# A change to a kernel

A Trainium2 kernel in raw Bass. Each change is traced through the code before it is run; then its result is given, and at the end why.

## The inputs

From the reference program:

~~~python
kernel_name = 'mk_xattn_ffn_d1_seqx_r4_a789c2'
~~~

The reference program's inputs, by name, type and shape:

~~~text
x: float32 [4, 512, 256]
ctx_1024: float32 [4, 512, 256]
L0_xattn_Wq: float32 [256, 256]
L0_xattn_bq: float32 [256]
L0_xattn_Wo: float32 [256, 256]
L0_xattn_bo: float32 [256]
L0_ffn_gate_w: float32 [8, 256]
L0_ffn_gate_b: float32 [8]
L0_ffn_w1: float32 [8, 256, 352]
L0_ffn_b1: float32 [8, 352]
L0_ffn_w3: float32 [8, 256, 352]
L0_ffn_b3: float32 [8, 352]
L0_ffn_w2: float32 [8, 352, 256]
L0_ffn_b2: float32 [8, 256]
L0_ffn_sw1: float32 [256, 352]
L0_ffn_sb1: float32 [352]
L0_ffn_sw3: float32 [256, 352]
L0_ffn_sb3: float32 [352]
L0_ffn_sw2: float32 [352, 256]
L0_ffn_sb2: float32 [256]
~~~

## The kernel

This version passes the check below. Parts that the changes do not touch are left out, as marked.

~~~python
from contextlib import ExitStack
import concourse.bass as bass
from concourse import mybir
ALU = mybir.AluOpType
ACT = mybir.ActivationFunctionType
AX_X = mybir.AxisListType.X
F32 = mybir.dt.float32
BF16 = mybir.dt.bfloat16
I32 = mybir.dt.int32
P = 128
EPS = 1e-5
TOP_K = 2
BF16_PAIR_OF_ONES = (1.0 + 127 / 2 ** 16)
def xattn_moe_kernel(nc, x, ctx_in, wq, bq, wo, bo, gate_wt, gate_b, w1, b1, w3, b3, w2, b2,
                     sw1, sb1, sw3, sb3, sw2, sb2, out):
    B, S, D = x.shape
    T = B * S
    NT = T // P
    TB = S // P
    DK = 16
    H = D // DK
    GH = 4
    NG = H // GH
    KC = D // P
    E, _, F = w1.shape
    FC = -(-F // P)
    FL = F - (FC - 1) * P
    MAX_BLOCKS = (T * TOP_K + E * (P - 1)) // P
    REG = T + P
    SPARE = E * REG
    SB = B - 2
    SPARE_BLOCKS = MAX_BLOCKS - T * TOP_K // P
    assert S == 512 and D == 256 and H == 16 and FL % 32 == 0 and FL < P
    SCALE = float(DK) ** -0.5
    x_v = x.rearrange("b (j p) d -> b p j d", p=P)
    ctx_v = ctx_in.rearrange("b (j p) d -> b p j d", p=P)
    out_v = out.rearrange("b (j p) d -> (b j) p d", p=P)
    q_dram = nc.dram_tensor("q_parts", (B, 3 * NG, DK, GH * S), BF16).ap()
    k_dram = nc.dram_tensor("k_parts", (B, 3 * NG, DK, GH * S), BF16).ap()
    xs_dram = nc.dram_tensor("slot_rows", (SPARE + SPARE_BLOCKS * P, D), F32).ap()
    os_dram = nc.dram_tensor("block_results", (MAX_BLOCKS * P, D), F32).ap()
    with ExitStack() as stack:
        def sb(name, shape, dt=F32):
            return stack.enter_context(nc.sbuf_tensor(name, shape, dt))
        def sem(name):
            return stack.enter_context(nc.semaphore(name))
# ... lines 47 to 70 left out
        sw2_sb = sb("sw2_sb", [P, FC, D])
        sb13_sb = sb("sb13_sb", [P, FC, 2])
        gw_sb = sb("gw_sb", [P, KC, E])
        gb_sb = sb("gb_sb", [P, E])
        W13_N, W2_N, B13_N = E * KC * 2 * F, E * FC * D, E * 2 * F
        QK_N, V_N, PR_N, VG_N = NG * GH * S // 2, NT * D, 8 * S, 2 * TB * GH * 32
# ... lines 77 to 89 left out
        PB = [("cst", 2 * TB * D), ("xT", KC * S), ("cT", KC * S), ("kf", KC * S), ("qf", KC * S),
              ("qparts", 3 * KC * S // 2), ("kparts", 3 * KC * S // 2)]
        FB = [("x2T", KC * T), ("sa", 2 * S), ("sz", 2 * S), ("shT", FC * S),
              ("xb", 2 * D), ("eo", 2 * D), ("xbT", 2 * D)]
        EB = [("eh", 2 * F), ("ehT", 2 * FC * P)]
        assert sum(n for _, n in EB) <= KC * SB * S
        work = sb("work", [P, max(sum(n for _, n in PB), sum(n for _, n in FB))])
        def carve(parts):
            at, got = 0, {}
            for name, n in parts:
                got[name] = work[:, at:at + n]
                at += n
            return got
# ... lines 103 to 110 left out
        x2T = fb["x2T"].rearrange("p (b k s) -> p b k s", b=B, k=KC)
        sh_a = fb["sa"].rearrange("p (r s) -> p r s", r=2)
        sh_z = fb["sz"].rearrange("p (r s) -> p r s", r=2)
        sh_hT = fb["shT"].rearrange("p (c s) -> p c s", c=FC)
        xb = fb["xb"].rearrange("p (r d) -> p r d", r=2)
        xbT = fb["xbT"].rearrange("p (r k s) -> p r k s", r=2, k=KC)
# ... lines 117 to 134 left out
        ones_b = sb("ones_b", [P, P], BF16)
        cum = sb("cum", [P, NT + 1, E])
        iota_e = sb("iota_e", [P, E])
        iota_n = sb("iota_n", [P, MAX_BLOCKS])
# ... lines 139 to 144 left out
        blkrow = sb("blkrow", [P, MAX_BLOCKS], I32)
        fill = sb("fill", [P, E], I32)
        cmpc = sb("cmpc", [P, E, NT])
        nblk = sb("nblk", [P, E])
# ... lines 149 to 157 left out
        ps = stack.enter_context(nc.psum_tensor("ps", [P, 8, 512], F32))
# ... lines 159 to 218 left out
        s_slots = sem("s_slots")
        s_fill = sem("s_fill")
        s_blk = sem("s_blk")
        s_place = sem("s_place")
        s_scat = sem("s_scat")
        s_up1 = sem("s_up1")
        s_a1 = sem("s_a1")
        s_z1 = sem("s_z1")
        s_h1 = sem("s_h1")
        s_dn1 = sem("s_dn1")
        s_y1 = sem("s_y1")
# ... lines 230 to 239 left out
        s_o = sem("s_o")
        s_oe = sem("s_oe")
        s_os = [sem(f"s_os{r}") for r in range(2)]
        s_g = [sem(f"s_g{r}") for r in range(4)]
        s_fin = sem("s_fin")
        s_out = sem("s_out")
        def loop(eng, lo, hi, body):
            with eng.Fori(lo, hi) as i:
                body(i)
        def pairs(eng, n, body):
            with eng.Fori(0, n // 2) as r:
                for par in range(2):
                    body(2 * r + par, par, r)
        SR = 7 * DK
        PRE = 2 * GH * TB + 1
        PER = NG * (GH * TB + 1)
        RING, BR, BS2, BPV = 4, 0, 4, 7
        S2_BANK = [n % 3 for n in range(GH * TB - 1)] + [1]
        def s2_before(n):
            m = n - 1
            while S2_BANK[m % (GH * TB)] != S2_BANK[n]:
                m -= 1
            return m
        def ring_base(b):
            return PRE + PER + (PER + TB) * (b - 1) if not isinstance(b, int) or b else PRE
        def step_units(g, with_wo, with_s1, with_m):
            units = []
            for t in range(TB):
                s1 = [("s1", t * TB + c) for c in range(TB)] if with_s1 else []
                m = [("m", 0)] if t == 1 and with_m else []
                units += s1[:1] + m + s1[1:]
                if g == 1 and with_wo:
                    units.append(("wo", t))
            return units
        def kinds(b, g):
            first, last = isinstance(b, int) and b == 0, isinstance(b, int) and b == B - 1
            return not first, not (last and g >= NG - 2), not (last and g == NG - 1)
        def batch_units(b):
            at, offs = 0, []
            for g in range(NG):
                offs.append(at)
                at += len(step_units(g, *kinds(b, g)))
            return offs, at
        def bank_of(b, k):
            return (ring_base(b if isinstance(b, int) and b == 0 else 1) + k) % RING
        RING_END = ring_base(B - 1) + batch_units(B - 1)[1]
        block = stack.enter_context(nc.Block())
        @block.sync
        def _(sp):
            sp.dma_start(bq_sb[:, :], bq.rearrange("(k p) -> p k", p=P)).then_inc(s_bq, 16)
            def load(b, r, n):
                if n:
                    sp.wait_ge(s_cTp, 2 * (b - 1))
                sp.dma_start(cst[:, r, :, :], ctx_v[b]).then_inc(s_c[r], 16)
# ... lines 294 to 315 left out
            for n, bias in enumerate((sb1, sb3)):
                sp.dma_start(sb13_sb[:, 0:FC - 1, n], bias[0:(FC - 1) * P].rearrange("(c p) -> p c", p=P)).then_inc(s_sw, 16)
                sp.dma_start(sb13_sb[0:FL, FC - 1, n:n + 1], bias[(FC - 1) * P:F].rearrange("(p a) -> p a", a=1)).then_inc(s_sw, 16)
            sp.dma_start(gw_sb[:, :, :], gate_wt.rearrange("(k p) e -> p k e", p=P)).then_inc(s_sw, 16)
            sp.dma_start(gb_sb[:, :], gate_b.rearrange("(a e) -> a e", a=1).to_broadcast([P, E])).then_inc(s_sw, 16)
            sp.dma_start(xs_dram[SPARE:SPARE + SPARE_BLOCKS * P, :].rearrange("(n p) d -> p n d", p=P),
                         zrow[:, :].rearrange("p (a d) -> p a d", a=1).to_broadcast([P, SPARE_BLOCKS, D])).then_inc(s_zero, 16)
            def parts_out(b, par, r):
                for ready, parts, dram, s in ((s_ks, kparts, k_dram, s_kd), (s_qs, qparts, q_dram, s_qd)):
                    sp.wait_ge(ready, b + 2)
                    sp.dma_start(dram[b].rearrange("(n g) d (h s) -> (g d h) n s", g=NG // KC, s=S),
                                 parts.rearrange("p t k s -> p (t k) s")).then_inc(s, 16)
            def stacks(b, g):
                qd, kd = (dram[b].rearrange("(t g) d s -> g t d s", g=NG)[g] for dram in (q_dram, k_dram))
                for part in range(2):
                    rows = slice(3 * DK * part, 3 * DK * (part + 1))
                    sp.dma_start(q_st[rows, g, :, :].rearrange("p h s -> p (h s)"),
                                 qd[part:part + 1].to_broadcast([3, DK, GH * S])).then_inc(s_st[g], 16)
                    sp.dma_start(k_st[rows, g, :, :].rearrange("p h s -> p (h s)"), kd).then_inc(s_st[g], 16)
                rows = slice(6 * DK, 7 * DK)
                sp.dma_start(q_st[rows, g, :, :].rearrange("p h s -> p (h s)"), qd[2]).then_inc(s_st[g], 16)
                sp.dma_start(k_st[rows, g, :, :].rearrange("p h s -> p (h s)"), kd[0]).then_inc(s_st[g], 16)
            parts_out(0, 0, 0)
            load(2, 0, 1)
# ... lines 340 to 351 left out
            def mrow(b, g, unit):
                sp.wait_ge(s_rc, RING + unit + 1)
                for part in range(2):
                    sp.dma_start(q_st[SR + part:SR + part + 1, g, :, :],
                                 mT[GH * TB * part:GH * TB * (part + 1), :]).then_inc(s_mrow[g], 16)
            mrow(0, 0, GH * TB)
            def steps(b):
                last = isinstance(b, int) and b == B - 1
                offs, _ = batch_units(b)
                for g in range(NG):
                    i = NG * b + g
                    if not (last and g == NG - 1):
                        mrow(b if g < NG - 1 else b + 1, (g + 1) % NG,
                             ring_base(b) + offs[g] + step_units(g, *kinds(b, g)).index(("m", 0)))
                    if not last:
                        sp.wait_ge(s_s2, GH * TB * (i + 1))
                        stacks(b + 1, g)
# ... lines 369 to 379 left out
            for n, bias in enumerate((b1, b3)):
                sp.dma_start(b13_sb[:, :, n * F:n * F + F],
                             bias.rearrange("(a e) f -> a e f", a=1).to_broadcast([P, E, F])).then_inc(s_ew, 16)
            sp.wait_ge(s_fill, 1)
            for e in range(E):
                behind = sp.value_load(fill[0:1, e:e + 1], min_val=0, max_val=SPARE - P)
                sp.dma_start(xs_dram[bass.ds(behind, P), :], zrow[:, :]).then_inc(s_zero, 16)
            def first_slot(n):
                return sp.value_load(blkrow[0:1, bass.ds(n, 1)], min_val=0, max_val=SPARE + (SPARE_BLOCKS - 1) * P)
            def rows_in(n, par, at):
                sp.wait_ge(s_xbp, n + 1)
                sp.dma_start(xb[:, par, :], xs_dram[bass.ds(at, P), :]).then_inc(s_xb[par], 16)
            def results_out(n, par):
                sp.wait_ge(s_oe, n + 3)
                sp.dma_start(os_dram.rearrange("(n p) d -> n p d", p=P)[n], e_o[:, par, :]).then_inc(s_os[par], 16)
            AHEAD = 4
# ... lines 396 to 401 left out
            def blocks(n, par, r):
                rows_in(n + AHEAD, par, first_slot(n + AHEAD))
                results_out(n, par)
            NP = (MAX_BLOCKS - AHEAD) // 2 * 2
# ... lines 406 to 415 left out
        def _(pool):
            chain = [0]
            def link(ins):
                chain[0] += 1
                ins.then_inc(s_pool, 1)
                pool.wait_ge(s_pool, chain[0])
# ... lines 422 to 426 left out
            for m in (ident, ident_b):
                pool.affine_select(out=m[:, :], in_=m[:, :], compare_op=ALU.not_equal, fill=1.0, base=0,
                                   pattern=[[-1, P]], channel_multiplier=1).then_inc(s_const, 1)
            pool.affine_select(out=tri[:, :], in_=tri[:, :], compare_op=ALU.is_gt, fill=0.0, base=0,
                               pattern=[[1, P]], channel_multiplier=-1).then_inc(s_const, 1)
            pool.memset(ones_b[:, :], 1.0).then_inc(s_const, 1)
# ... lines 433 to 441 left out
            def split(b):
                pool.wait_ge(s_kc, 2 * b + 1)
                pool.wait_ge(s_vp, 2 * b + 4)
                pool.tensor_tensor(kf[:, :, :], kf[:, :, :], kparts[:, 0, :, :], ALU.subtract).then_inc(s_kr, 1)
                pool.wait_ge(s_kc, 2 * b + 2)
                pool.tensor_tensor(kparts[:, 2, :, :], kf[:, :, :], kparts[:, 1, :, :], ALU.subtract).then_inc(s_ks, 1)
            for b in range(B):
                split(b)
            def v_group(b, g):
                i = NG * b + g
                if i >= 2:
                    pool.wait_ge(s_pv, TB * (i - 1) + 2)
                pool.tensor_copy(v_grp[:, g % 2, :, :, 0:DK],
                                 v_all[:, TB * b:TB * b + TB, g, :, :].rearrange("p j d h -> p j h d")).then_inc(s_vg, 1)
# ... lines 456 to 460 left out
            for b in range(B):
                pool.tensor_tensor(xres[:, TB * b:TB * b + TB, :], xres[:, TB * b:TB * b + TB, :],
                                   bo_sb[:, :].rearrange("p (a d) -> p a d", a=1).to_broadcast([P, TB, D]),
                                   ALU.add).then_inc(s_xbo, 1)
            def scale(i):
                g = i % NG
                pool.wait_ge(s_rsum, i + 1)
                if g % 2 == 0 and i >= 2:
                    pool.wait_ge(s_norm, i // 2)
                pool.tensor_tensor(tB[:, :, DK * (g % 2):DK * (g % 2) + DK], tA[:, :, 0:DK],
                                   rsum[:, :].rearrange("p (a b) -> p a b", b=1).to_broadcast([P, S // 32, DK]),
                                   ALU.mult).then_inc(s_scale, 1)
# ... lines 473 to 495 left out
        def _(act):
# ... lines 497 to 501 left out
            def rstd_guess(n, lo=0, hi=TB):
                act.wait_ge(s_var, n + 1)
                act.activation(lnv[:, lo:hi], var[:, lo:hi], ACT.Ln).then_inc(s_act, 1)
                act.wait_ge(s_act, n + 2)
                act.activation(y0[:, lo:hi], lnv[:, lo:hi], ACT.Exp, scale=-0.5).then_inc(s_y0, 1)
            def ctx_evac(b):
                act.wait_ge(s_kp, 2 * b + 2)
                for c in range(KC):
                    act.wait_ge(s_cTp, 2 * b + c + 1)
                    act.activation(cT[:, c, :], ps[:, 2 + c, :], ACT.Copy).then_inc(s_cT, 1)
            def tokens_evac(b):
                act.wait_ge(s_qp, 2 * b + 2)
                for c in range(KC):
                    act.wait_ge(s_xTp, 2 * b + c + 1)
                    act.activation(xT[:, c, :], ps[:, c, :], ACT.Copy).then_inc(s_xT, 1)
            def k_evac(b):
                act.wait_ge(s_vp, 2 * b + 2)
                act.wait_ge(s_ks, b + 1)
                for c in range(KC):
                    act.wait_ge(s_kp, 2 * b + c + 3)
                    act.activation(kf[:, c, :], ps[:, 6 + c, :], ACT.Identity, bias=bq_sb[:, c:c + 1]).then_inc(s_kf, 1)
            def q_evac(b):
                act.wait_ge(s_qs, b + 1)
                for c in range(KC):
                    act.wait_ge(s_qp, 2 * b + c + 3)
                    act.activation(qf[:, c, :], ps[:, 4 + c, :], ACT.Identity, bias=bqs_sb[:, c:c + 1],
                                   scale=SCALE).then_inc(s_qf, 1)
            def evac(b):
                tokens_evac(b)
                ctx_evac(b)
                k_evac(b)
                q_evac(b)
# ... lines 534 to 541 left out
            def exps(i):
                for t in range(TB):
                    act.wait_ge(s_pv, TB * i + t + 1)
                    for j in range(GH):
                        n = GH * t + j
                        act.wait_ge(s_s2, GH * TB * i + n + 1)
                        act.activation(probs[:, GH * (t % 2) + j, :], ps[:, BS2 + S2_BANK[n], :],
                                       ACT.Exp).then_inc(s_exp, 1)
# ... lines 550 to 552 left out
            def exps_and_guess(b):
                for g in range(NG):
                    exps(NG * b + g)
                    if g == 2:
                        rstd_guess(1 + b)
            loop(act, 1, B, exps_and_guess)
            def x2T_evac(b, bank):
                for c in range(KC):
                    act.wait_ge(s_gTp, 2 * b + c + 1)
                    act.activation(x2T[:, b, c, :], ps[:, bank + c, :], ACT.Copy).then_inc(s_gT, 1)
            def exp_logits(part, lo, hi):
                act.wait_ge(s_lsh, part + 1)
                act.activation(lex[:, lo:hi, :], lsh[:, lo:hi, :], ACT.Exp).then_inc(s_lex, 1)
            def sh_first(b, c):
                rows = P if c < FC - 1 else FL
                act.wait_ge(s_up1, FC * b + c + 1)
                act.activation(sh_a[0:rows, c % 2, :], ps[0:rows, 2 * (c % 2), :], ACT.Identity,
                               bias=sb13_sb[0:rows, c, 0:1]).then_inc(s_a1, 1)
            def sh_silu(b, c):
                rows = P if c < FC - 1 else FL
                act.wait_ge(s_z1, FC * b + c + 1)
                if c == 0:
                    act.wait_ge(s_dn1, 4 * b + 4)
                act.activation(sh_hT[0:rows, c, :], sh_z[0:rows, c % 2, :], ACT.Silu).then_inc(s_h1, 1)
            def shared(b):
                sh_first(b, 0)
                sh_first(b, 1)
                sh_silu(b, 0)
                sh_first(b, 2)
                sh_silu(b, 1)
                sh_silu(b, 2)
            exp_logits(0, 0, NT - TB)
            sh_first(0, 0)
            rstd_guess(1 + B)
            sh_first(0, 1)
            sh_silu(0, 0)
            sh_first(0, 2)
            sh_silu(0, 1)
            x2T_evac(B - 1, 4)
            sh_silu(0, 2)
            exp_logits(1, NT - TB, NT)
            for b in range(1, SB):
                shared(b)
            def x_evac(n, par):
                act.wait_ge(s_xbp, n + 3)
                act.wait_ge(s_up, n + 1)
                act.activation(xbT[:, par, :, :], ps[:, 0, 0:D].rearrange("p (k s) -> p k s", k=KC),
                               ACT.Copy).then_inc(s_xbe, 1)
            def h_make(n, par):
                act.wait_ge(s_z, n + 1)
                act.wait_ge(s_hp, n + 1)
                act.activation(e_h[:, par, :], e_z[:, par, :], ACT.Silu).then_inc(s_h, 1)
            def h_evac(n, par):
                act.wait_ge(s_hp, n + 3)
                act.wait_ge(s_o, n + 1)
                act.activation(e_hT[:, par, 0:FC - 1, :],
                               ps[:, 5, 0:(FC - 1) * P].rearrange("p (c s) -> p c s", c=FC - 1), ACT.Copy)
                act.activation(e_hT[0:FL, par, FC - 1, :], ps[0:FL, 5, (FC - 1) * P:FC * P], ACT.Copy).then_inc(s_hT, 1)
# ... lines 611 to 613 left out
            def blocks(n, par, r):
                h_evac(n, par)
                x_evac(n + 2, par)
                h_make(n + 1, 1 - par)
            NP = (MAX_BLOCKS - 2) // 2 * 2
            pairs(act, NP, blocks)
            for n in range(NP, MAX_BLOCKS):
                h_evac(n, n % 2)
                if n + 2 < MAX_BLOCKS:
                    x_evac(n + 2, n % 2)
                if n + 1 < MAX_BLOCKS:
                    h_make(n + 1, 1 - n % 2)
            for b in range(SB, B):
                shared(b)
        @block.vector
        def _(dve):
            for s, n in ((s_v, 2), (s_qs, 1), (s_rc, RING), (s_pvc, 1), (s_y1, 1), (s_upc, 2), (s_oe, 2)):
                dve.sem_inc(s, n)
            N_LN = 2 * TB + 4
            LN_X1 = 2 * NT + 8
            def norm_stats(at, tile, n=TB, first=0):
                for j in range(first, n):
                    dve.bn_stats(stats[:, at + j, :], xres[:, tile + j, :]).then_inc(s_ln, 1)
            def norm_means(at=0, n=TB):
                for j in range(at, at + n):
                    dve.bn_aggr(mv[:, j, :], stats[:, j, :]).then_inc(s_ln, 1)
            def norm_var(done, at=0, n=TB):
                dve.wait_ge(s_ln, done)
                dve.tensor_scalar_add(var[:, at:at + n], mv[:, at:at + n, 1], EPS).then_inc(s_var, 1)
            def norm_rstd(done, guess, at=0, n=TB):
                js = slice(at, at + n)
                dve.wait_ge(s_y0, guess + 1)
                dve.wait_ge(s_var, guess + 1)
                dve.tensor_tensor(newt[:, js], y0[:, js], y0[:, js], ALU.mult).then_inc(s_ln, 1)
                dve.wait_ge(s_ln, done + 1)
                dve.tensor_tensor(newt[:, js], newt[:, js], var[:, js], ALU.mult).then_inc(s_ln, 1)
                dve.wait_ge(s_ln, done + 2)
                dve.tensor_scalar(newt[:, js], newt[:, js], -0.5, 1.5, ALU.mult, ALU.add).then_inc(s_ln, 1)
                dve.wait_ge(s_ln, done + 3)
                dve.tensor_tensor(rstd[:, js], newt[:, js], y0[:, js], ALU.mult).then_inc(s_ln, 1)
            def norm_apply(done, at, tile):
                dve.wait_ge(s_ln, done)
                for j in range(TB):
                    ins = dve.tensor_scalar(xn[:, tile + j, :], xres[:, tile + j, :], mv[:, at + j, 0:1],
                                            rstd[:, at + j:at + j + 1], ALU.subtract, ALU.mult)
                ins.then_inc(s_xn, 1)
# ... lines 660 to 677 left out
            def project(b):
                dve.wait_ge(s_kf, 2 * b + 4)
                dve.wait_ge(s_kd, 16 * (b + 1))
                dve.tensor_copy(kparts[:, 0, :, :], kf[:, :, :]).then_inc(s_kc, 1)
                for half in range(2):
                    dve.wait_ge(s_vp, 2 * b + half + 3)
                    dve.tensor_copy(v_all[:, bass.ds(TB * b + 2 * half, 2), :, :, :].rearrange("p j g d h -> p (j g d h)"),
                                    ps[:, 2 + half, :]).then_inc(s_v, 1)
                c0 = 3 * b
                dve.wait_ge(s_qf, 2 * b + 4)
# ... lines 688 to 703 left out
            def scores_tile(n, bank, u, par):
                dve.wait_ge(s_rp, n + 1)
                dve.tensor_reduce(nmax[:, par, u:u + 1], ps[:, BR + bank, :], AX_X, ALU.max, negate=True).then_inc(s_rc, 1)
            def max_first(par, units_done):
                dve.wait_ge(s_rc, RING + units_done)
                dve.tensor_copy(mparts[:, 0, :], nmax[:, par, :]).then_inc(s_dve, 1)
            def max_second(par, c0):
                dve.wait_ge(s_dve, c0 + 1)
                dve.tensor_tensor(mparts[:, 1, :], nmax[:, par, :], mparts[:, 0, :], ALU.subtract).then_inc(s_mp, 1)
            def max_rows(n, bank):
                dve.wait_ge(s_rp, n + 1)
                dve.tensor_copy(mT[:, :], ps[0:2 * GH * TB, BR + bank, 0:P // 2].bitcast(BF16)).then_inc(s_rc, 1)
            def outputs_copy(i):
                dve.wait_ge(s_pv, 2 + TB * i + TB)
                if not (isinstance(i, int) and i == 0):
                    dve.wait_ge(s_scale, i)
                dve.transpose(tA[:, :, :].rearrange("p a b -> p (a b)"), ps[:, BPV, :]).then_inc(s_pvc, 1)
            def outputs_rsum(i):
                dve.wait_ge(s_pvc, i + 2)
                dve.reciprocal(rsum[:, :], tA[:, :, DK]).then_inc(s_rsum, 1)
            def outputs_back(i, g):
                if g % 2:
                    dve.wait_ge(s_scale, i + 1)
                    dve.transpose(aT[:, g // 2, :], tB[:, :, :].rearrange("p a b -> p (a b)")).then_inc(s_norm, 1)
            def normalise(i, g):
                outputs_copy(i)
                outputs_rsum(i)
                outputs_back(i, g)
            def x_one(n, bank, tile, k):
                dve.wait_ge(s_rp, n + 1)
                dve.tensor_tensor(xres[:, tile, :], ps[:, BR + bank, 0:D], xres[:, tile, :], ALU.add).then_inc(s_rc, 1)
            for n in range(2):
                for u in range(GH * TB):
# ... lines 737 to 743 left out
            STATS_AT = [0, 3, 6, 7]
# ... lines 745 to 807 left out
            def x2T_copy(b):
                for k in range(KC):
                    dve.wait_ge(s_gTp, KC * b + k + 1)
                    dve.tensor_copy(x2T[:, b, k, :], ps[:, k, :]).then_inc(s_gT, 1)
            def logits(lo, hi, bank):
                dve.wait_ge(s_gp, hi)
                dve.tensor_copy(lg[:, TB * lo:TB * hi, :],
                                ps[:, bank, 0:TB * E * (hi - lo)].rearrange("p (j e) -> p j e", e=E)).then_inc(s_gl, 1)
            def sh_product(b, c):
                n = FC * b + c
                rows = P if c < FC - 1 else FL
                dve.wait_ge(s_a1, n + 1)
                if n >= 2:
                    dve.wait_ge(s_h1, n - 1)
                dve.scalar_tensor_tensor(sh_z[0:rows, c % 2, :], ps[0:rows, 2 * (c % 2) + 1, :],
                                         sb13_sb[0:rows, c, 1:2], sh_a[0:rows, c % 2, :],
                                         ALU.add, ALU.mult).then_inc(s_z1, 1)
            def sh_add(b, half):
                tile = TB * b + 2 * half
                dve.wait_ge(s_dn1, 4 * b + 2 * half + 6)
                dve.tensor_tensor(xres[:, tile:tile + 2, :],
                                  ps[:, 6 + half, :].rearrange("p (j d) -> p j d", j=2),
                                  xres[:, tile:tile + 2, :], ALU.add).then_inc(s_y1, 1)
            def link(ins):
                c[0] += 1
                ins.then_inc(s_dve, 1)
                dve.wait_ge(s_dve, c[0])
            def over_e(v, n):
                return v.rearrange("p (j a) -> p j a", a=1).to_broadcast([P, n, E])
            def over_j(v, n):
                return v.rearrange("p (a e) -> p a e", a=1).to_broadcast([P, n, E])
            def shift_logits(lo, hi):
                n, js = hi - lo, slice(lo, hi)
                link(dve.reduce_max(rt1[:, js], lg[:, js, :], axis=AX_X))
                dve.tensor_tensor(lsh[:, js, :], lg[:, js, :], over_e(rt1[:, js], n), ALU.subtract).then_inc(s_lsh, 1)
            def choose(part, lo, hi):
# ... lines 844 to 847 left out
                link(dve.tensor_tensor(sco[:, js, :], lex[:, js, :], over_e(rt2[:, js], n), ALU.mult))
                link(dve.tensor_tensor(bia[:, js, :], sco[:, js, :], over_j(gb_sb[:, :], n), ALU.add))
                for k in range(TOP_K):
                    link(dve.reduce_max(rt1[:, js], bia[:, js, :], axis=AX_X))
# ... lines 852 to 855 left out
                    if k + 1 < TOP_K:
                        link(dve.scalar_tensor_tensor(bia[:, js, :], oneh[:, k, js, :], -3.0e38, bia[:, js, :],
                                                      ALU.mult, ALU.add))
                dve.tensor_tensor(selb[:, js, :], oneh[:, 0, js, :], oneh[:, 1, js, :], ALU.add).then_inc(s_sel, 1)
            def weights(lo, hi):
                js = slice(lo, hi)
                for k in range(TOP_K):
                    link(dve.tensor_tensor(cand[:, js, :], sco[:, js, :], oneh[:, k, js, :], ALU.mult))
                    link(dve.reduce_sum(rw[:, k, js], cand[:, js, :], axis=AX_X))
            def places():
                link(dve.scalar_tensor_tensor(shift[:, :], bend[:, 0:E], float(P), iota_r[:, :], ALU.mult, ALU.subtract))
                link(dve.tensor_tensor(cand[:, :, :], cnt[:, 0, :, :], cum[:, 0:NT, :], ALU.add))
                link(dve.tensor_tensor(cand[:, :, :], cand[:, :, :], over_j(shift[:, :], NT), ALU.add))
                for k in range(TOP_K):
                    link(dve.tensor_tensor(lsh[:, :, :], cand[:, :, :], oneh[:, k, :, :], ALU.mult))
                    link(dve.reduce_sum(slotf[:, k, :], lsh[:, :, :], axis=AX_X))
                dve.tensor_copy(place[:, :, :], slotf[:, :, :]).then_inc(s_place, 1)
            def take_counts(part, lo, hi):
                dve.wait_ge(s_cnt, part + 1)
                n = hi - lo
                dve.tensor_copy(cnt[:, :, lo:hi, :], ps[:, 7, 0:2 * n * E].rearrange(
                    "p (a j e) -> p a j e", a=2, j=n)).then_inc(s_cntc, 1)
                dve.wait_ge(s_cntc, part + 1)
            def slots(lo, hi):
                js = slice(lo, hi)
                for j in range(lo, hi):
                    link(dve.tensor_tensor(cum[:, j + 1, :], cnt[:, 1, j, :], cum[:, j, :], ALU.add))
                link(dve.tensor_tensor(cand[:, js, :], cnt[:, 0, js, :], cum[:, js, :], ALU.add))
                for k in range(TOP_K):
                    link(dve.tensor_tensor(lsh[:, js, :], cand[:, js, :], oneh[:, k, js, :], ALU.mult))
                    link(dve.reduce_sum(slotf[:, k, js], lsh[:, js, :], axis=AX_X))
                dve.tensor_copy(slot[:, :, js], slotf[:, :, js]).then_inc(s_slots, 1)
            def block_table():
                dve.tensor_copy(fill[:, :], cum[:, NT, :]).then_inc(s_fill, 1)
                link(dve.tensor_tensor(total[:, :], cum[:, NT, :], cum[:, 0, :], ALU.subtract))
                link(dve.tensor_tensor(cmpc[:, :, :],
                                       total[:, :].rearrange("p (e a) -> p e a", a=1).to_broadcast([P, E, NT]),
                                       iota_c[:, :].rearrange("p (a n) -> p a n", a=1).to_broadcast([P, E, NT]), ALU.is_gt))
                link(dve.reduce_sum(nblk[:, :], cmpc[:, :, :], axis=AX_X))
                link(dve.tensor_scalar(skip[:, :], nblk[:, :], -float(P), float(REG), ALU.mult, ALU.add))
                for e in range(E):
                    link(dve.tensor_tensor(bend[:, e + 1:e + 2], bend[:, e:e + 1], nblk[:, e:e + 1], ALU.add))
                link(dve.tensor_tensor(cmpn[:, :, :],
                                       iota_n[:, :].rearrange("p (n a) -> p n a", a=1).to_broadcast([P, MAX_BLOCKS, E]),
                                       bend[:, 1:E + 1].rearrange("p (a e) -> p a e", a=1).to_broadcast([P, MAX_BLOCKS, E]),
                                       ALU.is_ge))
                link(dve.reduce_sum(blkf[:, :], cmpn[:, :, :], axis=AX_X))
                link(dve.tensor_scalar_min(blkf[:, :], blkf[:, :], float(E - 1)))
                link(dve.tensor_copy(blk[:, :], blkf[:, :]))
                link(dve.tensor_tensor(cmpn[:, :, :], cmpn[:, :, :],
                                       skip[:, :].rearrange("p (a e) -> p a e", a=1).to_broadcast([P, MAX_BLOCKS, E]),
                                       ALU.mult))
                link(dve.reduce_sum(rowf[:, :], cmpn[:, :, :], axis=AX_X))
                link(dve.scalar_tensor_tensor(rowf[:, :], iota_n[:, :], float(P), rowf[:, :], ALU.mult, ALU.add))
                dve.tensor_copy(blkrow[:, :], rowf[:, :]).then_inc(s_blk, 1)
            steps(0)
# ... lines 912 to 919 left out
            normalise(NG * B - 1, NG - 1)
            link(dve.memset(sh_hT[96:128, FC - 1, :], 1.0))
            link(dve.memset(bend[:, 0:1], 0.0))
            link(dve.tensor_copy(cum[:, 0, :], iota_r[:, :]))
            dve.wait_ge(s_sw, 16 * 11)
            choose(0, 0, NT - TB)
            sh_product(0, 0)
            for half in range(2):
                tile = NT - TB + 2 * half
                dve.wait_ge(s_lastp, half + 1)
                dve.tensor_tensor(xres[:, tile:tile + 2, :], ps[:, 4 + half, :].rearrange("p (j d) -> p j d", j=2),
                                  xres[:, tile:tile + 2, :], ALU.add).then_inc(s_lastx, 1)
            dve.wait_ge(s_lastx, 2)
            last = LN_X1 + N_LN * (B - 1)
# ... lines 934 to 940 left out
            norm_apply(last + N_LN, 0, NT - TB)
            sh_product(0, 1)
            sh_product(0, 2)
            logits(B - 1, B, 4)
            dve.wait_ge(s_gl, 2)
            shift_logits(NT - TB, NT)
            choose(1, NT - TB, NT)
            sh_add(0, 0)
            sh_add(0, 1)
            sh_product(1, 0)
            sh_product(1, 1)
            take_counts(1, NT - TB, NT)
            slots(NT - TB, NT)
            sh_product(1, 2)
            block_table()
            sh_add(1, 0)
            sh_add(1, 1)
            weights(0, NT)
            places()
            dve.wait_ge(s_up1, FC * SB)
            link(dve.memset(e_hT[96:128, :, FC - 1, :], 1.0))
            dve.wait_ge(s_h1, FC * SB)
            A3 = c[0]
            dve.wait_ge(s_ew, 16 * (3 * E + 4))
            def blocks(n, par):
                ex = dve.value_load(blk[0:1, bass.ds(n, 1)], min_val=0, max_val=E - 1)
                dve.wait_ge(s_upa, n + 1)
                if not isinstance(n, int) or n:
                    dve.wait_ge(s_z, n)
                dve.tensor_tensor(e_a[:, :], ps[:, 1 + 2 * par, 0:F], b13_sb[:, ex, 0:F], ALU.add).then_inc(s_dve, 1)
                dve.wait_ge(s_up, n + 3)
                dve.tensor_tensor(e_c[:, :], ps[:, 2 + 2 * par, 0:F], b13_sb[:, ex, F:2 * F], ALU.add).then_inc(s_upc, 1)
                dve.wait_ge(s_dve, A3 + 1 + n)
                dve.wait_ge(s_upc, n + 3)
                dve.wait_ge(s_h, n + 1)
                dve.tensor_tensor(e_z[:, par, :], e_a[:, :], e_c[:, :], ALU.mult).then_inc(s_z, 1)
            def results(n, par, r):
                dve.wait_ge(s_o, n + 3)
                dve.wait_ge(s_os[par], 16 * r + 16)
                dve.tensor_copy(e_o[:, par, :], ps[:, 6 + par, 0:D]).then_inc(s_oe, 1)
            blocks(0, 0)
            def pair(n, par, r):
                blocks(n + 1, 1 - par)
                results(n, par, r)
            NP = (MAX_BLOCKS - 1) // 2 * 2
# ... lines 986 to 990 left out
            A4 = A3 + MAX_BLOCKS
            def combine(j):
                dve.wait_ge(s_g[j % 4], 32 * (j // 4) + 32)
                dve.scalar_tensor_tensor(xres[:, j, :], gath[:, j % 4, 0, :], rw[:, 0, j:j + 1], xres[:, j, :],
                                         ALU.mult, ALU.add).then_inc(s_dve, 1)
                dve.wait_ge(s_dve, A4 + j + 1)
                dve.scalar_tensor_tensor(xres[:, j, :], gath[:, j % 4, 1, :], rw[:, 1, j:j + 1], xres[:, j, :],
                                         ALU.mult, ALU.add).then_inc(s_fin, 1)
            product, add = sh_product, sh_add
            between = {0: [(product, SB, 0)], 2: [(product, SB, 1)], 4: [(product, SB, 2)],
                       6: [(add, SB, 0)], 7: [(add, SB, 1)],
                       8: [(product, SB + 1, 0)], 10: [(product, SB + 1, 1)], 11: [(product, SB + 1, 2)],
                       12: [(add, SB + 1, 0)], 14: [(add, SB + 1, 1)]}
            for j in range(NT):
                for step, b, part in between.get(j, []):
                    step(b, part)
                if j >= TB * SB and j % 2 == 0:
                    dve.wait_ge(s_y1, 1 + j // 2 + 1)
                combine(j)
        @block.tensor
        def _(pe):
            for s, n in ((s_kp, 2), (s_qp, 2), (s_vp, 2), (s_pv, 2), (s_dn1, 4), (s_xbp, 2),
# ... lines 1013 to 1016 left out
                def ctx_transpose():
                    pe.wait_ge(s_c[par], 16 * r + 16)
                    pe.wait_ge(s_v, 2 * b + 2)
                    for c in range(KC):
                        for j in range(TB):
                            ins = pe.transpose(ps[:, 2 + c, P * j:P * j + P], cst[:, par, j, P * c:P * c + P], ident[:, :])
                        ins.then_inc(s_cTp, 1)
                def tokens_transpose():
                    pe.wait_ge(s_xn, b + 1)
                    pe.wait_ge(s_xT, 2 * b + 2)
                    for c in range(KC):
                        for j in range(TB):
                            ins = pe.transpose(ps[:, c, P * j:P * j + P], xn_tile(b, j, c), ident[:, :])
                        ins.then_inc(s_xTp, 1)
                def k_product():
                    pe.wait_ge(s_cT, 2 * b + 4)
                    pe.wait_ge(s_kf, 2 * b + 2)
                    for c in range(KC):
                        for k in range(KC):
                            ins = pe.matmul(ps[:, 6 + c, :], wq_sb[:, k, P * c:P * c + P], cT[:, k, :],
                                            start=(k == 0), stop=(k == KC - 1))
                        ins.then_inc(s_kp, 1)
# ... lines 1039 to 1061 left out
            def xn_tile(b, j, c):
                return xn[:, TB * b + j, P * c:P * c + P]
# ... lines 1064 to 1068 left out
            def scores_for_max(n, bank, slot_, u):
                j, c = u // TB, u % TB
                pe.wait_ge(s_rc, n + 1)
                pe.matmul(ps[:, BR + bank, :], q_st[0:SR, slot_, j, P * c:P * c + P], k_st[0:SR, slot_, j, :],
                          start=True, stop=True).then_inc(s_rp, 1)
            def maxima(n, bank, i):
                pe.wait_ge(s_rc, n + 1)
                pe.wait_ge(s_mp, i + 1)
                pe.transpose(ps[0:2 * GH * TB, BR + bank, 0:P // 2].bitcast(BF16),
                             mparts[:, :, :].rearrange("p a b -> p (a b)"), ident_b[:, :]).then_inc(s_rp, 1)
            def out_projection(n, bank, j):
                pe.wait_ge(s_rc, n + 1)
                for g in range(NG // 2):
                    ins = pe.matmul(ps[:, BR + bank, 0:D], aT[:, g, P * j:P * j + P], wo_sb[:, g, :],
                                    start=(g == 0), stop=(g == NG // 2 - 1))
                ins.then_inc(s_rp, 1)
            def weighted_sum(i, g, t):
                pe.wait_ge(s_exp, 4 + GH * (TB * i + t + 1))
                if t == 0:
                    pe.wait_ge(s_pvc, i + 1)
                    pe.wait_ge(s_vg, i + 1)
                for j in range(GH):
                    ins = pe.matmul(ps[32 * j:32 * j + 32, BPV, :], v_grp[:, g % 2, t, j, :],
                                    probs[:, 4 * (t % 2) + j, :], start=(t == 0), stop=(t == TB - 1))
                ins.then_inc(s_pv, 1)
# ... lines 1094 to 1100 left out
            def router_transpose(b, bank):
                pe.wait_ge(s_xn, B + b + 1)
                pe.wait_ge(s_gT, 2 * b + 2)
                for c in range(KC):
                    for j in range(TB):
                        ins = pe.transpose(ps[:, bank + c, P * j:P * j + P], xn_tile(b, j, c), ident[:, :])
                    ins.then_inc(s_gTp, 1)
            def router_product(b, bank):
                pe.wait_ge(s_gT, 2 * b + 4)
                for j in range(TB):
                    at = E * (TB * b + j if b < B - 1 else j)
                    for k in range(KC):
                        ins = pe.matmul(ps[:, bank, at:at + E], x2T[:, b, k, P * j:P * j + P], gw_sb[:, k, :],
                                        start=(k == 0), stop=(k == KC - 1))
                ins.then_inc(s_gp, 1)
            ROUTER_AT = {(2, 2): [(router_transpose, 0, 0)],
# ... lines 1117 to 1162 left out
            pe.wait_ge(s_exp, 4 + GH * TB * NG * B)
            def counts(part, lo, hi):
                pe.wait_ge(s_sel, part + 1)
                pe.wait_ge(s_y1, 2 * part + 1)
                sel = selb[:, lo:hi, :].rearrange("p j e -> p (j e)")
                n = (hi - lo) * E
                pe.matmul(ps[:, 7, 0:n], tri[:, :], sel, start=True, stop=True)
                pe.matmul(ps[:, 7, n:2 * n], ones_b[:, :], sel, start=True, stop=True).then_inc(s_cnt, 1)
            def sh_up(b, c):
                n = FC * b + c
                rows = P if c < FC - 1 else FL
                if n >= 2:
                    pe.wait_ge(s_z1, n - 1)
                for half in range(2):
                    for k in range(KC):
                        ins = pe.matmul(ps[0:rows, 2 * (c % 2) + half, :],
                                        sw13_sb[:, k, F * half + P * c:F * half + P * c + rows],
                                        x2T[:, b, k, :], start=(k == 0), stop=(k == KC - 1))
                ins.then_inc(s_up1, 1)
            def sh_down(b):
                pe.wait_ge(s_h1, FC * b + FC)
                pe.wait_ge(s_y1, 2 * b + 1)
                for j in range(TB):
                    for c in range(FC):
                        rows = P if c < FC - 1 else FL + 1
                        ins = pe.matmul(ps[:, 6 + j // 2, D * (j % 2):D * (j % 2) + D], sh_hT[0:rows, c, P * j:P * j + P],
                                        sw2_sb[0:rows, c, :], start=(c == 0), stop=(c == FC - 1))
                    ins.then_inc(s_dn1, 1)
            sh_up(0, 0)
            pe.wait_ge(s_norm, NG // 2 * B)
            for j in range(TB):
# ... lines 1194 to 1199 left out
            pe.wait_ge(s_pvc, 1 + NG * B)
            counts(0, 0, NT - TB)
            sh_up(0, 1)
            sh_up(0, 2)
            pe.wait_ge(s_lastx, 2)
            router_transpose(B - 1, 4)
            router_product(B - 1, 4)
            pe.wait_ge(s_cntc, 1)
            sh_down(0)
            sh_up(1, 0)
            sh_up(1, 1)
            counts(1, NT - TB, NT)
            sh_up(1, 2)
            pe.wait_ge(s_cntc, 2)
            sh_down(1)
            pe.wait_ge(s_ew, 16 * (3 * E + 4))
            pe.wait_ge(s_blk, 1)
            pe.wait_ge(s_gl, 2)
            pe.wait_ge(s_y1, 1 + 2 * SB)
            pe.wait_ge(s_z1, FC * SB)
            def expert_of(n):
                return pe.value_load(blk[0:1, bass.ds(n, 1)], min_val=0, max_val=E - 1)
            def x_transpose(n, par, r):
                pe.wait_ge(s_xb[par], 16 * r + 16)
                pe.wait_ge(s_xbe, n + 1)
                for k in range(KC):
                    ins = pe.transpose(ps[:, 0, P * k:P * k + P], xb[:, par, P * k:P * k + P], ident[:, :])
                ins.then_inc(s_xbp, 1)
            def up(n, par, half, ex):
                if half == 0:
                    pe.wait_ge(s_xbe, n + 2)
                    pe.wait_ge(s_upc, n + 1)
                for k in range(KC):
                    ins = pe.matmul(ps[:, 1 + 2 * par + half, 0:F], xbT[:, par, k, :],
                                    w13_sb[:, ex, k, F * half:F * half + F], start=(k == 0), stop=(k == KC - 1))
                ins.then_inc((s_upa, s_up)[half], 1)
            def h_transpose(n, par):
                pe.wait_ge(s_h, n + 3)
                pe.wait_ge(s_hT, n + 1)
                for c in range(FC):
                    rows = P if c < FC - 1 else FL
                    ins = pe.transpose(ps[0:rows, 5, P * c:P * c + P], e_h[:, par, P * c:P * c + rows], ident[:, :])
                ins.then_inc(s_hp, 1)
            def down(n, par, ex):
                pe.wait_ge(s_hT, n + 2)
                pe.wait_ge(s_oe, n + 1)
                for c in range(FC):
                    rows = P if c < FC - 1 else FL + 1
                    ins = pe.matmul(ps[:, 6 + par, 0:D], e_hT[0:rows, par, c, :], w2_sb[0:rows, ex, c, :],
                                    start=(c == 0), stop=(c == FC - 1))
                ins.then_inc(s_o, 1)
            def step(n, par, r):
                if not isinstance(n, int) or n + 1 < MAX_BLOCKS:
                    ex_next = expert_of(n + 1)
                    up(n + 1, 1 - par, 0, ex_next)
                h_transpose(n, par)
                if not isinstance(n, int) or n + 2 < MAX_BLOCKS:
                    x_transpose(n + 2, par, r + 1)
                if not isinstance(n, int) or n + 1 < MAX_BLOCKS:
                    up(n + 1, 1 - par, 1, ex_next)
                down(n, par, expert_of(n))
            x_transpose(0, 0, 0)
            x_transpose(1, 1, 0)
            ex_first = expert_of(0)
            up(0, 0, 0, ex_first)
            up(0, 0, 1, ex_first)
            NP = (MAX_BLOCKS - 2) // 2 * 2
            pairs(pe, NP, step)
            for n in range(NP, MAX_BLOCKS):
                step(n, n % 2, n // 2)
            pe.wait_ge(s_xbe, 1 + MAX_BLOCKS)
            pe.wait_ge(s_upc, 2 + MAX_BLOCKS)
            for b in range(SB, B):
                for c in range(FC):
                    sh_up(b, c)
                pe.wait_ge(s_oe, 2 + MAX_BLOCKS)
                sh_down(b)
_NAMES = ["x", "ctx_1024", "L0_xattn_Wq", "L0_xattn_bq", "L0_xattn_Wo", "L0_xattn_bo", "L0_ffn_gate_w",
          "L0_ffn_gate_b", "L0_ffn_w1", "L0_ffn_b1", "L0_ffn_w3", "L0_ffn_b3", "L0_ffn_w2", "L0_ffn_b2",
          "L0_ffn_sw1", "L0_ffn_sb1", "L0_ffn_sw3", "L0_ffn_sb3", "L0_ffn_sw2", "L0_ffn_sb2"]
def kernel(**inputs):
    import numpy as _np
    import concourse.bacc as _bacc
    from concourse import mybir as _mybir
    from concourse.bass_utils import run_bass_kernel_spmd as _run
    nc = _bacc.Bacc("TRN2", target_bir_lowering=False, num_devices=1)
    arrays, args = {}, []
    for name in _NAMES:
# ... lines 1288 to 1294 left out
        args.append(nc.dram_tensor(f"in_{name}", a.shape, _mybir.dt.from_np(a.dtype), kind="ExternalInput").ap())
    shape = inputs["x"].shape
    out = nc.dram_tensor("out_x", shape, _mybir.dt.float32, kind="ExternalOutput").ap()
# ... lines 1298 to 1301 left out
~~~

## The check

Each version is built for the chip and then run in the instruction-level simulator with its race detector on. The run must end, and the outputs must be finite and agree with the reference within bounds. A version can fail by a data race, a semaphore race, a deadlock, NaN or inf, wrong values, a read of memory that it has not written, or a refusal by the build. The simulator fills memory that was never written with NaN and refuses most reads of bytes that still belong to an earlier tile.

## Change 1, to the kernel above

~~~diff
--- before.py
+++ after.py
@@ -29,6 +29,7 @@
     REG = T + P
     SPARE = E * REG
     SB = B - 2
+    EARLY = 2
     SPARE_BLOCKS = MAX_BLOCKS - T * TOP_K // P
     assert S == 512 and D == 256 and H == 16 and FL % 32 == 0 and FL < P
     SCALE = float(DK) ** -0.5
@@ -593,6 +594,10 @@
             exp_logits(1, NT - TB, NT)
             for b in range(1, SB):
                 shared(b)
+            for c in range(EARLY):
+                sh_first(SB, c)
+            for c in range(EARLY):
+                sh_silu(SB, c)
             def x_evac(n, par):
                 act.wait_ge(s_xbp, n + 3)
                 act.wait_ge(s_up, n + 1)
@@ -623,7 +628,10 @@
                     x_evac(n + 2, n % 2)
                 if n + 1 < MAX_BLOCKS:
                     h_make(n + 1, 1 - n % 2)
-            for b in range(SB, B):
+            for c in range(EARLY, FC):
+                sh_first(SB, c)
+                sh_silu(SB, c)
+            for b in range(SB + 1, B):
                 shared(b)
         @block.vector
         def _(dve):
@@ -886,7 +894,6 @@
                     link(dve.reduce_sum(slotf[:, k, js], lsh[:, js, :], axis=AX_X))
                 dve.tensor_copy(slot[:, :, js], slotf[:, :, js]).then_inc(s_slots, 1)
             def block_table():
-                dve.tensor_copy(fill[:, :], cum[:, NT, :]).then_inc(s_fill, 1)
                 link(dve.tensor_tensor(total[:, :], cum[:, NT, :], cum[:, 0, :], ALU.subtract))
                 link(dve.tensor_tensor(cmpc[:, :, :],
                                        total[:, :].rearrange("p (e a) -> p e a", a=1).to_broadcast([P, E, NT]),
@@ -948,18 +955,21 @@
             sh_add(0, 0)
             sh_add(0, 1)
             sh_product(1, 0)
-            sh_product(1, 1)
             take_counts(1, NT - TB, NT)
             slots(NT - TB, NT)
+            dve.tensor_copy(fill[:, :], cum[:, NT, :]).then_inc(s_fill, 1)
+            sh_product(1, 1)
             sh_product(1, 2)
             block_table()
             sh_add(1, 0)
             sh_add(1, 1)
+            for ch in range(EARLY):
+                sh_product(SB, ch)
             weights(0, NT)
             places()
             dve.wait_ge(s_up1, FC * SB)
             link(dve.memset(e_hT[96:128, :, FC - 1, :], 1.0))
-            dve.wait_ge(s_h1, FC * SB)
+            dve.wait_ge(s_h1, FC * SB + EARLY)
             A3 = c[0]
             dve.wait_ge(s_ew, 16 * (3 * E + 4))
             def blocks(n, par):
@@ -997,10 +1007,9 @@
                 dve.scalar_tensor_tensor(xres[:, j, :], gath[:, j % 4, 1, :], rw[:, 1, j:j + 1], xres[:, j, :],
                                          ALU.mult, ALU.add).then_inc(s_fin, 1)
             product, add = sh_product, sh_add
-            between = {0: [(product, SB, 0)], 2: [(product, SB, 1)], 4: [(product, SB, 2)],
-                       6: [(add, SB, 0)], 7: [(add, SB, 1)],
-                       8: [(product, SB + 1, 0)], 10: [(product, SB + 1, 1)], 11: [(product, SB + 1, 2)],
-                       12: [(add, SB + 1, 0)], 14: [(add, SB + 1, 1)]}
+            between = {0: [(product, SB, EARLY)], 2: [(product, SB + 1, 0)], 4: [(add, SB, 0), (add, SB, 1)],
+                       6: [(product, SB + 1, 1)], 8: [(product, SB + 1, 2)],
+                       10: [(add, SB + 1, 0)], 11: [(add, SB + 1, 1)]}
             for j in range(NT):
                 for step, b, part in between.get(j, []):
                     step(b, part)
@@ -1207,16 +1216,18 @@
             pe.wait_ge(s_cntc, 1)
             sh_down(0)
             sh_up(1, 0)
+            counts(1, NT - TB, NT)
             sh_up(1, 1)
-            counts(1, NT - TB, NT)
             sh_up(1, 2)
             pe.wait_ge(s_cntc, 2)
             sh_down(1)
+            for c in range(EARLY):
+                sh_up(SB, c)
             pe.wait_ge(s_ew, 16 * (3 * E + 4))
             pe.wait_ge(s_blk, 1)
             pe.wait_ge(s_gl, 2)
             pe.wait_ge(s_y1, 1 + 2 * SB)
-            pe.wait_ge(s_z1, FC * SB)
+            pe.wait_ge(s_z1, FC * SB + EARLY)
             def expert_of(n):
                 return pe.value_load(blk[0:1, bass.ds(n, 1)], min_val=0, max_val=E - 1)
             def x_transpose(n, par, r):
@@ -1269,11 +1280,14 @@
                 step(n, n % 2, n // 2)
             pe.wait_ge(s_xbe, 1 + MAX_BLOCKS)
             pe.wait_ge(s_upc, 2 + MAX_BLOCKS)
-            for b in range(SB, B):
-                for c in range(FC):
-                    sh_up(b, c)
-                pe.wait_ge(s_oe, 2 + MAX_BLOCKS)
-                sh_down(b)
+            for c in range(EARLY, FC):
+                sh_up(SB, c)
+            sh_up(SB + 1, 0)
+            pe.wait_ge(s_oe, 2 + MAX_BLOCKS)
+            sh_down(SB)
+            for c in range(1, FC):
+                sh_up(SB + 1, c)
+            sh_down(SB + 1)
 _NAMES = ["x", "ctx_1024", "L0_xattn_Wq", "L0_xattn_bq", "L0_xattn_Wo", "L0_xattn_bo", "L0_ffn_gate_w",
           "L0_ffn_gate_b", "L0_ffn_w1", "L0_ffn_b1", "L0_ffn_w3", "L0_ffn_b3", "L0_ffn_w2", "L0_ffn_b2",
           "L0_ffn_sw1", "L0_ffn_sb1", "L0_ffn_sw3", "L0_ffn_sb3", "L0_ffn_sw2", "L0_ffn_sb2"]
~~~

### Trace

1. The hunks, in the diff's order.
 - The constant `EARLY = 2`.
 - ACT, before the expert blocks: `sh_first(SB, 0..1)`, then `sh_silu(SB, 0..1)`. These touch sh_a, sh_z, sh_hT, s_up1, s_a1, s_z1, s_h1 and PSUM banks 0 and 2.
 - ACT, after the blocks: `sh_first/sh_silu(SB, c)` for c from EARLY, then `shared` from SB + 1.
 - DVE: the fill copy leaves `block_table` and goes right after `slots`; `sh_product(1, 1)` goes after it; `sh_product(SB, 0..1)` is added after `sh_add(1, 1)`; the s_h1 wait rises by EARLY.
 - DVE: the `between` table is rewritten.
 - PE: `counts(1, ...)` (bank 7) goes before `sh_up(1, 1)`; `sh_up(SB, 0..1)` is added after `sh_down(1)`; the s_z1 wait rises by EARLY.
 - PE tail: new order `sh_up(SB, 2)`, `sh_up(SB+1, 0)`, `sh_down(SB)`, `sh_up(SB+1, 1..2)`, `sh_down(SB+1)`.

2. Sizes. `shared` handles c = 0, 1, 2, so FC = 3. The old `between` table serves tiles 8 to 15 through SB and SB + 1 with TB = 4, so NT = 16, B = 4, SB = 2. The index n = FC*b + c is 6, 7, 8 for batch 2 and 9, 10, 11 for batch 3. The bank pair goes by `2 * (c % 2) + half`, so c = 0 and c = 2 both use banks 0 and 1. Across a batch boundary, c = 2 then c = 0, two consecutive values of n share a pair.

3. Does moving `counts(1)` ahead of `sh_up(1, 1)` block? It waits for s_sel ≥ 2 and s_y1 ≥ 3. DVE issues `choose(1, ...)` and both `sh_add(0, ...)` before `sh_product(1, 0)`. s_y1 starts at 1 and reaches 3 by them. `sh_down(0)`, which they need, precedes on PE. Bank 7, read by `sh_add(0, 1)`, is free by s_y1 = 3. DVE's `take_counts` then needs s_cnt 2, which depends on no batch 1 product: `sh_up(1, 0)`, ahead of it on PE, waits s_z1 ≥ 2 only. No cycle.

4. The moved product: `sh_product(1, 1)` is n = 4 and waits s_a1 ≥ 5 and s_h1 ≥ 3. PE gives s_up1 = 5 by `sh_up(1, 1)`, and ACT gives s_a1 = 5 before `sh_silu(1, 0)`. `sh_up(1, 2)` waits s_z1 ≥ 4, given by `sh_product(1, 0)`. The chain advances.

5. The fill copy reads `cum[:, NT, :]`, written in `slots` through `link`, which waits each add out. s_fill still gets exactly one increment, as `sp.wait_ge(s_fill, 1)` expects. It merely arrives earlier.

6. Early PE work: `sh_up(2, 0)`, n = 6, waits s_z1 ≥ 5. Banks 0 and 1 were last read by batch 1, c = 2, whose product raises s_z1 to 6. Is the sixth increment covered? `sh_down(1)` stands before it with `pe.wait_ge(s_h1, FC * b + FC)`, that is s_h1 ≥ 6. `sh_silu(1, 2)` gives that sixth value after waiting s_z1 ≥ 6. So the wait inside `sh_up` is one short at a batch boundary, and the preceding `sh_down` is what makes it safe. `sh_up(2, 1)` uses banks 2 and 3 and waits s_z1 ≥ 6; its last reader was n = 4.

7. Early DVE work: `sh_product(2, 0)` writes sh_z half 0, last read by `sh_silu(1, 2)`, the sixth s_h1. Its own wait is s_h1 ≥ 5. `sh_add(1, 0)` before it waits s_dn1 ≥ 10, which needs `sh_down(1)`, which needs s_h1 ≥ 6. Covered. On ACT, `sh_first(2, 0)` rewrites sh_a half 0 after `sh_silu(1, 2)` waited s_z1 ≥ 6. `sh_silu(2, 0)` waits s_dn1 ≥ 12, the end of `sh_down(1)`. All are closed.

8. The expert phase. PE's `pe.wait_ge(s_z1, FC * SB + EARLY)` demands 8, so `sh_first` and `sh_product` of both early chunks have read banks 0 to 3 before `x_transpose` writes bank 0. DVE waits s_h1 ≥ 8 before the blocks, so both early sh_z halves have been consumed. sh_hT chunks 0 and 1 of batch 2 must survive the blocks. sh_hT has its own place in FB beside xb, eo and xbT; the EB assertion bounds eh and ehT by KC*SB*S, the size of the first SB batches of x2T. The lines that place them are left out. x2T for batches 2 and 3 lies beyond that bound.

9. The PE tail, with values. s_z1 is already 8 on arrival, since step 8's wait demanded it.
 - `sh_up(2, 2)`: n = 8, waits s_z1 ≥ 7, already met. It writes banks 0 and 1 with FL rows and raises s_up1 to 9.
 - `sh_up(3, 0)`: n = 9, waits `pe.wait_ge(s_z1, n - 1)`, that is s_z1 ≥ 8, already met. It writes `ps[0:rows, 2 * (c % 2) + half, :]` with c = 0, banks 0 and 1 again, all 128 rows.
 Who reads banks 0 and 1 between the two? ACT's `sh_first(2, 2)` reads bank 0 after s_up1 ≥ 9. DVE's `sh_product(2, 2)`, at j = 0 of the combine loop, reads bank 1 after s_a1 ≥ 9 and raises s_z1 to 9. Neither precedes s_z1 = 8.

10. Does another wait hold `sh_up(3, 0)` back? Between the two calls no line stands. `pe.wait_ge(s_oe, 2 + MAX_BLOCKS)` and `sh_down(SB)` come after it. The removed loop ran `sh_down(2)`, with s_h1 ≥ 9 and hence s_z1 ≥ 9, before `sh_up(3, 0)`; that order covered the short wait, as in step 6. The new order takes it away. PE is free to run the next matmuls directly after `sh_up(2, 2)`, while ACT and DVE are still reading the same banks and quadrants. The Trainium skill's PSUM page states that a TensorE write and a ScalarE or VectorE read of one bank and quadrant collide without arbitration, and that guarding must be by bank and quadrant. This is an unordered write against reads on every schedule.

11. Remaining places. `sh_product(3, 0)` at j = 2 writes sh_z half 0 with s_h1 ≥ 8 while `sh_silu(2, 2)`, the ninth, reads it. It also waits s_a1 ≥ 10, raised by `sh_first(3, 0)`, which follows `sh_silu(2, 2)` in the ACT queue. That is same-engine order ahead of the increment awaited, so the read is covered without a direct wait. `sh_add(2, 0)` at j = 4 needs s_dn1 ≥ 14 from `sh_down(2)`, which needs s_h1 ≥ 9 from work at j = 0. `sh_up(3, 1)` waits s_z1 ≥ 9 and `sh_up(3, 2)` waits 10. Combine at j = 8 wants s_y1 ≥ 6 and at j = 12 wants 8; the adds at 4, 10 and 11 supply them. No deadlock appears.

12. Weighing. The hoisted batch 2 chunks, the moved counts and the fill copy hold. `sh_up(SB + 1, 0)`, issued before `sh_down(SB)`, overwrites banks 0 and 1 with nothing ordering it behind `sh_first(2, 2)` and `sh_product(2, 2)`. Wrong values could follow in tiles 8 to 11, but the unordered access is met first. The forecast is a data race in PSUM.

Verdict before the run: it fails with a data race (chance of passing: 4 in 100).

### Result

The version failed with a data race.

~~~text
PsumBankConflict: PSUM bank conflict (core 0): Activation READ(ps) and the earlier PE WRITE(ps) both use PSUM bank 0, partitions 0-31, and nothing orders them: the earlier instruction is PE instruction #1542 and engine Activation is only synchronized with PE instructions through #1540.
Prior Instruction I-5596 :  PE Matmult out=[dt.float32@ps_set:[[4096, 128], [1, 512]]] in=[dt.float32@work_set+3584:[[9216, 128], [1, 512]], dt.float32@sw13_sb_set+704:[[1408, 128], [1, 128]]] start_tensor_calc=False stop_tensor_calc=True tile_size=(128, 128) tile_position=(0, 0) 
Current Instruction I-1673 : ACT Activation wait:S[s_up1]>=9 out=[dt.float32@work_set+4096:[[9216, 96], [1, 512]]] in=[dt.float32@ps_set:[[4096, 96], [1, 512]], dt.float32@sb13_sb_set+4:[[6, 96], [1, 1]], 1, 0] func=ActivationFunctionType.Identity  update:S[s_a1]++1
~~~

## Trying a fix

Steps 9 and 10 found it: PE #1542, with `work_set+3584`, is `sh_up(3, 0)`; the ACT read of 96 partitions at `s_up1`>=9 is `sh_first(2, 2)`. At c = 0 `sh_up` must await `s_z1` ≥ n. Step 11's `s_h1` wait has the same slip.

~~~diff
--- before.py
+++ after.py
@@ -827,5 +827,5 @@
                 dve.wait_ge(s_a1, n + 1)
                 if n >= 2:
-                    dve.wait_ge(s_h1, n - 1)
+                    dve.wait_ge(s_h1, n - 1 if c else n)
                 dve.scalar_tensor_tensor(sh_z[0:rows, c % 2, :], ps[0:rows, 2 * (c % 2) + 1, :],
                                          sb13_sb[0:rows, c, 1:2], sh_a[0:rows, c % 2, :],
@@ -1182,5 +1182,5 @@
                 rows = P if c < FC - 1 else FL
                 if n >= 2:
-                    pe.wait_ge(s_z1, n - 1)
+                    pe.wait_ge(s_z1, n - 1 if c else n)
                 for half in range(2):
                     for k in range(KC):
~~~

`sh_up(3, 0)` now waits for `s_z1` ≥ 9, raised by `sh_product(2, 2)` after `s_a1` ≥ 9, so both readers of banks 0 and 1 are done. `sh_product(3, 0)` waits for `s_h1` ≥ 9, which `sh_silu(2, 2)` gives from the same product. Neither wait needs later PE or DVE work, so no cycle forms; at earlier batches both counts are already met. What remains is a hidden fault in placements left out. Chance of passing: 91 in 100.

The patched version passed the check.

The run confirms that the two waits together pass the check; the patched version was not run on a chip. It cures the fault: `sh_up(3, 0)` now follows both reads of n = 8. Given up is only the overlap of those matmuls with these reads; the order ahead of `sh_down(SB)` stays. The `s_z1` hunk was not tested alone, so the need for the `s_h1` hunk is not proven.

## Why change 1 failed

A wait of n - 1 covers a buffer whose index alternates with n. Here the index restarts with c at each batch, and FC = 3 is odd. Before the change `sh_down(b)` stood at each such boundary and supplied the missing count.

A chip is exposed to the same collision: the code does not order the write behind the reads, and the Trainium skill's PSUM page says such a meeting is not arbitrated. Not run there.

The trace in hindsight. The forecast was right; steps 9 and 10 decided it. The recounted values hold: `s_z1` wants 8 at n = 9 in the failing version, and `s_y1` wants 6 at j = 8 and 8 at j = 12.

The spot of step 11 has a direct wait in the patched version: `sh_product(3, 0)` asks for `s_h1` ≥ 9. Step 8 rested partly on left-out placement lines; that the patched version passes with the early work kept settles its doubt for the simulator.

To carry over. When work between two producers of a double-buffered pair, in PSUM or in SBUF, is moved, check that the wait's running count and the buffer index follow the same counter; where c restarts at an odd FC, `n - 1` is one short and the wait that was moved away may have been the cover.
